# Transformer layer: rotary grouped-query attention, gated feed-forward with scaled weights, two normalisations

A Trainium2 kernel in raw Bass, and a series of changes to it. Each change is traced through the code, then its result is given.

For each of four batches TensorE projects queries, keys and values, VectorE and GpSimd apply the rotary tables, and ScalarE, VectorE and GpSimd split the results into a high and a low part that the sync engine stores to `q_parts` and `k_parts`. Attention then runs over 8 pairs of 4 halves: the parts are loaded into two 64-row groups of `q_sb`, `k_max` and `k_sb`, holding three 16-row high and low products each. `max_block` writes score blocks to a ring of three PSUM banks for the row maxima, whose negated shift enters `scores` through two further rows of `q_sb` against rows of -1 in `k_sb`. The probabilities are multiplied with the values, normalised, projected with `wo`, normalised again and passed through the gated feed-forward. Every engine has its own instruction stream, and counted semaphores alone order them.

## The inputs

The reference program's inputs, by name, type and shape:

~~~text
L0_attn_hidden_states: float32 [4, 1024, 256]
L0_attn_wq: float32 [256, 256]
L0_attn_wk: float32 [256, 64]
L0_attn_wv: float32 [256, 64]
L0_attn_wo: float32 [256, 256]
L0_ffn_gate_w: int32 [1024, 256]
L0_ffn_gate_scale: float32 [1024]
L0_ffn_up_w: int32 [1024, 256]
L0_ffn_up_scale: float32 [1024]
L0_ffn_down_w: int32 [256, 1024]
L0_ffn_down_scale: float32 [256]
~~~

## The kernel

This version passes the check below. Parts that the changes do not touch are left out, as marked.

~~~python
from contextlib import ExitStack
import concourse.bass as bass
from concourse import mybir
B, S, E = 4, 1024, 256
T = B * S
H, HKV, D = 16, 4, 16
G = H // HKV
I = 1024
ZERO_POINT = 128.0
EPS = 1e-5
P = 128
CH = 512
KE = E // P
KI = I // P
HALF = D // 2
PAIRS = B * HKV // 2
UNITS = 2
QH = S // CH
KT = S // P
COMBOS = 3
GROUPS = 2
GROUP = P // GROUPS
ROWS = COMBOS * D
Q_PART, K_PART = (0, 0, 1), (0, 1, 0)
TERMS = 16 * GROUPS * COMBOS
SHIFT = 2
SHIFTS = 16 * GROUPS * SHIFT
QT = CH // P
MAXES = G * QT * QH
RING = MAXES + 1
BANKS = 3
EARLY = 5
MIXED = (0, 1, 3, 4, 6)
PER = UNITS * G * S // P
HALVES = UNITS * QH
STORES = 16 * (G + 1)
QK = 3
PARTS = (2, 4, 7)
LAG = 2
TT = CH // P
fp32 = mybir.dt.float32
f32r = mybir.dt.float32r
i32 = mybir.dt.int32
ALU = mybir.AluOpType
ACT = mybir.ActivationFunctionType
AX = mybir.AxisListType
def layer(nc, x, xT, wq, wk, wv, wo, gate_w, gate_scale, up_w, up_scale, down_w, down_scale,
          cos, sin_q, sin_k, identity, out):
    ctx = ExitStack()
    with ctx:
        def sb(name, shape, dt=fp32, scope=ctx):
            return scope.enter_context(nc.sbuf_tensor(name, shape, dt))
        def sem(name):
            return ctx.enter_context(nc.semaphore(name))
        q_parts = nc.dram_tensor("q_parts", (2, PAIRS, UNITS, G * D, S), fp32).ap()
        k_parts = nc.dram_tensor("k_parts", (2, B * HKV, D, S + CH), fp32).ap()
        sums_d = nc.dram_tensor("sums_d", (UNITS * G, S), fp32).ap()
        inv_d = nc.dram_tensor("inv_d", (UNITS * G, S), fp32).ap()
        v_all = sb("v_all", [P, B * HKV, KT, 2 * D])
        attn = sb("attn", [P, PAIRS, S])
        wo_sb = sb("wo_sb", [P, KE, E])
        wo_h, wo_l = sb("wo_h", [P, KE, E], f32r), sb("wo_l", [P, KE, E], f32r)
        ident = sb("ident", [P, P])
        gate_s, up_s = sb("gate_s", [P, KI]), sb("up_s", [P, KI])
        down_s = sb("down_s", [P, E])
        neg_half = sb("neg_half", [P, TT])
# ... lines 67 to 96 left out
        w_f = sb("w_f", [P, KE * I], fp32, two)
        q_sb = [sb(f"q_sb{k}", [P, G // GROUPS, CH], f32r, two) for k in range(HALVES)]
        k_max = [sb(f"k_max{s}", [P, S + CH], f32r, two) for s in range(UNITS)]
        k_sb = [sb(f"k_sb{s}", [P, S], f32r, two) for s in range(UNITS)]
        v_sb = [sb(f"v_sb{s}", [P, KT, 2 * D], fp32, two) for s in range(UNITS)]
        above = [sb(f"above{c}", [P, CH], fp32, two) for c in range(2)]
        probs = [sb(f"probs{c}", [P, G, CH], fp32, two) for c in range(2)]
        block_max = [sb(f"block_max{c}", [P, MAXES], fp32, two) for c in range(2)]
        row_max = [sb(f"row_max{c}", [P, G * QT], fp32, two) for c in range(2)]
        shift = [sb(f"shift{c}", [G * QT, SHIFT, P], f32r, two) for c in range(2)]
        two.close()
        three = ExitStack()
        attn_h = [sb(f"attn_h{c}", [P, KE, CH], f32r, three) for c in range(2)]
        x_res = [sb(f"x_res{c}", [P, TT, E], fp32, three) for c in range(2)]
        x1T_h, x1T_l = [sb("x1T_h0", [P, KE, CH], f32r, three)], [sb("x1T_l0", [P, KE, CH], f32r, three)]
        x1 = [sb(f"x1_{c}", [P, TT, E], fp32, three) for c in range(2)]
        stats2 = sb("stats2", [P, TT, 6], fp32, three)
        mean_var2 = sb("mean_var2", [P, TT, 2], fp32, three)
        var_eps2 = sb("var_eps2", [P, TT], fp32, three)
        rstd2 = sb("rstd2", [P, TT], fp32, three)
        x1T_h.append(sb("x1T_h1", [P, KE, CH], f32r, three))
        x1T_l.append(sb("x1T_l1", [P, KE, CH], f32r, three))
        silu = [sb(f"silu{c}", [P, CH], fp32, three) for c in range(2)]
        hid = [sb(f"hid{c}", [P, CH], fp32, three) for c in range(2)]
        hid_h, hid_l = sb("hid_h", [P, KI, CH], f32r, three), sb("hid_l", [P, KI, CH], f32r, three)
        y = [v_all[:, TT * c:TT * (c + 1)].rearrange("p u t d -> p u (t d)") for c in range(2)]
        three.close()
        pair_bank = [ctx.enter_context(nc.psum_tensor(f"pair_bank{c}", [P, 2, CH], fp32)) for c in range(2)]
        ring_bank = [ctx.enter_context(nc.psum_tensor(f"ring_bank{c}", [P, CH], fp32)) for c in range(BANKS)]
        pv_bank = ctx.enter_context(nc.psum_tensor("pv_bank", [P, CH], fp32))
        sum_bank = [pv_bank, ring_bank[2]]
        proj_loaded, consts_loaded = sem("proj_loaded"), sem("consts_loaded")
        weights_loaded = sem("weights_loaded")
        x_loaded = [sem(f"x_loaded{c}") for c in range(2)]
        proj_ready, qk_used, v_used = sem("proj_ready"), sem("qk_used"), sem("v_used")
        parts_ready, rot_ready, hi_ready = sem("parts_ready"), sem("rot_ready"), sem("hi_ready")
        lo_ready = [sem(f"lo_ready{j}") for j in range(QK)]
        stored = [sem(f"stored{c}") for c in range(2 * QK)]
        gap_ready, gap_h_ready, gap_l_ready, gap_stored = (sem(n) for n in ("gap_ready", "gap_h_ready", "gap_l_ready", "gap_stored"))
        memsets, cleared = sem("memsets"), sem("cleared")
        q_loaded = [sem(f"q_loaded{k}") for k in range(HALVES)]
        kmax_loaded = [sem(f"kmax_loaded{s}") for s in range(UNITS)]
        kv_loaded = [sem(f"kv_loaded{s}") for s in range(UNITS)]
        shift_loaded = [sem(f"shift_loaded{k}") for k in range(HALVES)]
        scores_ready, probs_ready, pv_done = sem("scores_ready"), sem("probs_ready"), sem("pv_done")
        above_ready = sem("above_ready")
        ring_ready, ring_used, row_max_ready = sem("ring_ready"), sem("ring_used"), sem("row_max_ready")
        shift_h_ready = sem("shift_h_ready")
        pv_copied = sem("pv_copied")
        attn_stored = [sem(f"attn_stored{c}") for c in range(QH)]
        sums_loaded, inv_ready, inv_stored, inv_loaded, norm_done = (sem(n) for n in ("sums_loaded", "inv_ready", "inv_stored", "inv_loaded", "norm_done"))
        raw_loaded, w_cast, w_high, w_split = sem("raw_loaded"), sem("w_cast"), sem("w_high"), sem("w_split")
        low_ready, low_loaded, any_low_ready, use_low_ready = sem("low_ready"), sem("low_loaded"), sem("any_low_ready"), sem("use_low_ready")
        wo_h_ready, wo_split, attn_h_ready = sem("wo_h_ready"), sem("wo_split"), sem("attn_h_ready")
        attn_in_ready, res_loaded = sem("attn_in_ready"), [sem(f"res_loaded{c}") for c in range(2)]
        wo_ready, res_added, stats_ready, mv_ready = sem("wo_ready"), sem("res_added"), sem("stats_ready"), sem("mv_ready")
        eps_added, rstd_ready, x1_ready = sem("eps_added"), sem("rstd_ready"), sem("x1_ready")
        x1T_ready, x1T_h_ready, x1T_l_ready = sem("x1T_ready"), sem("x1T_h_ready"), sem("x1T_l_ready")
        gu_ready, silu_ready, hid_ready, hid_h_ready, hid_l_ready = sem("gu_ready"), sem("silu_ready"), sem("hid_ready"), sem("hid_h_ready"), sem("hid_l_ready")
        down_ready, scaled, sum_ready = sem("down_ready"), sem("scaled"), sem("sum_ready")
        stats2_ready, mv2_ready, eps2_added, rstd2_ready, y_ready = sem("stats2_ready"), sem("mv2_ready"), sem("eps2_added"), sem("rstd2_ready"), sem("y_ready")
        out_stored = [sem(f"out_stored{c}") for c in range(2)]
        xT_v = xT.rearrange("(k p) t -> p k t", p=P)
        x_v = x.rearrange("(c t p) e -> c p t e", p=P, t=TT)
        out_v = out.rearrange("(c t p) e -> c p t e", p=P, t=TT)
        def paired(half, t, r):
            return half < 2 or (r == 0 and t in MIXED)
        def blocks(half, t):
            return [(r, (2 if paired(half, t, r) else 0) if i == 0 else 1) for i in range(2) for r in range(GROUPS)]
        by_act, places, splits = [], {}, {}
        def place(key, act):
            places[key] = len(by_act)
            by_act.append(act)
# ... lines 170 to 176 left out
        def taken(pos):
            part = by_act[:pos + 1]
            return (above_ready, sum(part)) if by_act[pos] else (ring_used, len(part) - sum(part))
        def taken_through(key):
            pos = places[key]
            return ring_used, pos + 1 - sum(by_act[:pos + 1])
        last_reader = {}
        for (half, e), pos in places.items():
            if e != "split" and by_act[pos]:
                last_reader[taken(pos)[1]] = taken(places[half, e + GROUPS])
        def max_pair(t):
            return t % QT, t // QT
        def stores(slot):
            return 16 * 2 * (1 if slot % QK < 2 else 2)
        def each(n, body):
            for i in range(n):
                body(i, i == 0, i == n - 1)
        block = ctx.enter_context(nc.Block())
        @block.sync
        def _(sp):
            def load_q(pair, k):
                s, qh = k // QH, k % QH
                for r in range(GROUPS):
                    for combo in range(COMBOS):
                        src = q_parts[Q_PART[combo], pair, s].rearrange("(j r) t -> r j t", r=D)
                        row = r * GROUP + combo * D
                        sp.dma_start(q_sb[k][row:row + D].bitcast(fp32), src[:, 2 * r:2 * r + 2, qh * CH:(qh + 1) * CH]).then_inc(q_loaded[k], 16)
            def load_k(dst, pair, s, done):
                for r in range(GROUPS):
                    for combo in range(COMBOS):
                        row = r * GROUP + combo * D
                        part = k_parts[K_PART[combo], 2 * pair + s]
                        sp.dma_start(dst[s][row:row + D].bitcast(fp32), part if dst is k_max else part[:, 0:S]).then_inc(done[s], 16)
            def load_kv(pair, s):
                load_k(k_sb, pair, s, kv_loaded)
                sp.dma_start(v_sb[s][:], v_all[:, 2 * pair + s]).then_inc(kv_loaded[s], 16)
            def load_x(b, c):
                sp.dma_start(x_in[c][:], xT_v[:, :, bass.ds(b * S + c * CH, CH)]).then_inc(x_loaded[c], 16)
            load_x(0, 0)
            for dst, src in ((wq_sb, wq), (wk_sb, wk), (wv_sb, wv)):
                sp.dma_start(dst[:], src.rearrange("(k p) n -> p k n", p=P)).then_inc(proj_loaded, 16)
            for dst, src in ((cos_sb, cos), (sinq_sb, sin_q), (sink_sb, sin_k)):
                sp.dma_start(dst[:], src).then_inc(consts_loaded, 16)
            load_x(0, 1)
            for dst, src in ((ident, identity), (wo_sb, wo.rearrange("(k p) n -> p k n", p=P)), (gate_s, gate_scale),
                             (up_s, up_scale), (down_s, down_scale)):
                sp.dma_start(dst[:], src).then_inc(weights_loaded, 16)
            def projections(b, first, last):
                if last:
                    for slot in range(2 * QK):
                        sp.wait_ge(stored[slot], stores(slot))
                    sp.wait_ge(gap_stored, 64)
                    sp.wait_ge(v_used, 2)
                    sp.wait_ge(memsets, 18)
                    load_k(k_max, 0, 0, kmax_loaded)
                    for k in range(QH):
                        load_q(0, k)
                    load_kv(0, 0)
                    load_k(k_max, 0, 1, kmax_loaded)
                    load_q(0, QH)
                for c in range(2):
                    cols = slice(c * CH, (c + 1) * CH)
                    if not last:
                        sp.wait_ge(proj_ready, 8 * b + 4 * c + 4)
                        load_x(b + 1, c)
                    for j in range(QK):
                        slot = QK * c + j
                        for part, buf, ready, count in ((0, high, hi_ready, 2 * QK * b + slot + 1), (1, low, lo_ready[j], 2 * b + c + 1)):
                            sp.wait_ge(ready, count)
                            if j < 2:
                                dst = q_parts[part, bass.ds(2 * b, 2)].rearrange("q s (j r) t -> (q s j) r t", r=D)
                                sp.dma_start(dst[:, j * HALF:(j + 1) * HALF, cols], buf[slot][:].bitcast(fp32)).then_inc(stored[slot], 16)
                            else:
                                dst = k_parts[part, bass.ds(HKV * b, HKV)]
                                for half in range(2):
                                    src = buf[slot][half * 32:half * 32 + 32, :]
                                    sp.dma_start(dst[:, half * HALF:(half + 1) * HALF, cols], src.bitcast(fp32)).then_inc(stored[slot], 16)
                store_gap(b)
            def store_gap(b):
                for part, buf, ready in ((0, gap_h, gap_h_ready), (1, gap_l, gap_l_ready)):
                    sp.wait_ge(ready, b + 1)
                    dst = k_parts[part, bass.ds(HKV * b, HKV)]
                    for half in range(2):
                        sp.dma_start(dst[:, half * HALF:(half + 1) * HALF, S:S + CH], buf[half * 32:half * 32 + 32, :].bitcast(fp32)).then_inc(gap_stored, 16)
            each(B, projections)
            for slot in range(2 * QK):
                sp.wait_ge(stored[slot], stores(slot) * B)
            sp.wait_ge(gap_stored, 64 * B)
            sp.wait_ge(v_used, 2 * B)
            def store_pv(pair, k):
                s, qh = k // QH, k % QH
                cols = slice(qh * CH, (qh + 1) * CH)
                sp.wait_ge(pv_copied, HALVES * pair + k + 1)
                for j in range(G):
                    rows = slice(s * 64 + j * D, s * 64 + (j + 1) * D)
                    sp.dma_start(attn[rows, pair, cols], pv_sb[qh][32 * j:32 * j + D, :]).then_inc(attn_stored[qh], 16)
                sp.dma_start(sums_d[s * G:(s + 1) * G, cols], pv_sb[qh][D::2 * D, :]).then_inc(attn_stored[qh], 16)
            def load_sums(pair):
                for c in range(QH):
                    sp.wait_ge(attn_stored[c], 2 * STORES * pair + 2 * STORES)
                sp.dma_start(sums[:], sums_d.rearrange("h (i u) -> (h i) u", u=PER)).then_inc(sums_loaded, 16)
# ... lines 278 to 285 left out
            def load_shift(pair, k, split):
                sp.wait_ge(*split)
                for r in range(GROUPS):
                    heads = G // GROUPS * QT
                    for o in range(SHIFT):
                        row = r * GROUP + ROWS + o
                        dst = q_sb[k][row:row + 1].rearrange("o j (q p) -> o (j q) p", p=P)
                        sp.dma_start(dst.bitcast(fp32), shift[k % 2][r * heads:(r + 1) * heads, o, :].bitcast(fp32)).then_inc(shift_loaded[k], 16)
            load_shift(0, 0, taken_through((0, "split")))
            def attention(p, first, last):
                for k in range(HALVES):
# ... lines 297 to 304 left out
                    if k == 0:
                        if not last:
                            sp.wait_ge(*taken_through((n + 1, MAXES - 1)))
                            load_k(k_max, p + 1, 0, kmax_loaded)
                        if not first:
                            sp.wait_ge(pv_done, 8 * n)
                        load_kv(p, 1)
                    if k == QH and not last:
                        sp.wait_ge(pv_done, 8 * n)
                        load_kv(p + 1, 0)
                        sp.wait_ge(*taken_through((n + 1, MAXES - 1)))
                        load_k(k_max, p + 1, 1, kmax_loaded)
                    if k == 1 and not first:
                        sp.wait_ge(sums_loaded, 16 * p)
# ... lines 319 to 328 left out
                    if k == HALVES - 1 and last:
                        sp.wait_ge(low_ready, 3)
                        sp.dma_start(low_row[:].rearrange("o (p n) -> o p n", n=3), low_max[:]).then_inc(low_loaded, 16)
                    if k < HALVES - 1:
                        load_shift(p, k + 1, taken_through((n + 1, "split")))
                    elif not last:
                        load_shift(p + 1, 0, taken_through((n + 1, "split")))
            each(PAIRS, attention)
            store_pv(PAIRS - 1, HALVES - 1)
            load_sums(PAIRS - 1)
            spread_inverses(PAIRS - 1)
            def store_y(m, c, count):
                sp.wait_ge(y_ready, count)
                sp.dma_start(out_v[m], y[c][:]).then_inc(out_stored[c], 16)
            def ffn(b, first, last):
                for c in range(2):
                    m = 2 * b + c
                    if not last:
                        sp.wait_ge(x1_ready, TT * m + TT)
                        sp.dma_start(x_res[c][:], x_v[m + 2]).then_inc(res_loaded[c], 16)
                    if not (first and c == 0):
                        store_y(m - 1, 1 - c, TT * m)
            each(B, ffn)
            store_y(2 * B - 1, 1, 2 * B * TT)
            for c in range(2):
                sp.wait_ge(out_stored[c], 16 * B)
        @block.gpsimd
        def _(pool):
            pool.memset(v_all[:, :, :, D:2 * D], 1.0).then_inc(memsets, 1)
            pool.memset(neg_half[:], -0.5).then_inc(memsets, 1)
            pool.wait_ge(memsets, 2)
            for s in range(UNITS):
                for r in range(GROUPS):
                    upper = slice(r * GROUP + GROUP // 2, (r + 1) * GROUP)
                    pool.memset(k_sb[s][upper].bitcast(fp32), -1.0).then_inc(memsets, 1)
                    pool.memset(k_max[s][upper].bitcast(fp32), 0.0).then_inc(memsets, 1)
            for k in range(HALVES):
                for r in range(GROUPS):
                    upper = slice(r * GROUP + GROUP // 2, (r + 1) * GROUP)
                    pool.memset(q_sb[k][upper].bitcast(fp32), 0.0).then_inc(memsets, 1)
            pool.wait_ge(memsets, 18)
            def low_part(n, slot, j, guard):
                rows = P if j < 2 else HKV * D
                if guard is not None:
                    pool.wait_ge(*guard)
                pool.wait_ge(hi_ready, n + 1)
                src = rotated[j] if j < 2 else rotated_k[slot // QK]
                pool.tensor_tensor(low[slot][0:rows], src[0:rows], high[slot][0:rows].bitcast(fp32), ALU.subtract).then_inc(lo_ready[j], 1)
            def projections(b, first, last):
                for c in range(2):
                    for j in range(QK):
                        n = 2 * QK * b + QK * c + j
                        slot = QK * c + j
                        rows = P if j < 2 else HKV * D
                        pool.wait_ge(parts_ready, PARTS[-1] * (2 * b + c) + PARTS[j])
                        if not (first and c == 0):
                            pool.wait_ge(lo_ready[j], 2 * b + c)
                        if j == QK - 1 and not first:
                            pool.wait_ge(gap_ready, b)
                        dst = rotated[j] if j < 2 else rotated_k[c]
                        pool.tensor_tensor(dst[0:rows], by_cos[slot % 2][0:rows], by_sin[slot % 2][0:rows],
                                           ALU.add if j else ALU.subtract).then_inc(rot_ready, 1)
                        if j == 0 and c:
                            low_part(n - 1, QK - 1, QK - 1, None if first else (stored[QK - 1], stores(QK - 1) * b))
                        if j == 0 and c == 0 and not first:
                            low_part(n - 1, 2 * QK - 1, QK - 1, None)
                        if j == 2:
                            low_part(n - 1, slot - 1, 1, None if first else (stored[slot - 1], stores(slot - 1) * b))
                if not first:
                    pool.wait_ge(stored[2 * QK - 1], stores(QK - 1) * b)
            each(B, projections)
            low_part(2 * QK * B - 1, 2 * QK - 1, QK - 1, None)
            for slot in range(2 * QK):
                pool.wait_ge(stored[slot], stores(slot) * B)
# ... lines 403 to 418 left out
            def normalize(p, first, last):
                for c in range(QH):
                    pool.wait_ge(attn_stored[c], 2 * STORES * p + 2 * STORES)
                pool.wait_ge(inv_loaded, 16 * UNITS * G * (p + 1))
                pool.tensor_tensor(attn[:, p, :], attn[:, p, :], inv_rows[:], ALU.mult).then_inc(norm_done, 1)
            def rsqrt(count, ve, r, added, done):
                pool.wait_ge(added, count)
                pool.tensor_tensor(r[:], ve[:], neg_half[:], ALU.pow).then_inc(done, 1)
# ... lines 427 to 447 left out
        def _(dve):
            dve.wait_ge(consts_loaded, 16 * 3)
            def projections(b, first, last):
                for c in range(2):
                    cols = slice(c * CH, (c + 1) * CH)
                    for j in range(QK):
                        n = 2 * QK * b + QK * c + j
# ... lines 455 to 457 left out
                        if j < 2:
                            dve.wait_ge(proj_ready, 8 * b + 4 * c + 2)
                            if not (first and QK * c + j < 2):
                                dve.wait_ge(rot_ready, n - 1)
                            dve.tensor_tensor(by_cos[slot][:], pair_bank[c][:, j, :], cos_sb[:, cols], ALU.mult).then_inc(parts_ready, 1)
                            dve.tensor_tensor(by_sin[slot][:], pair_bank[c][:, 1 - j, :], sinq_sb[:, cols], ALU.mult).then_inc(parts_ready, 1)
                        else:
                            rows, mid = HKV * D, HKV * HALF
                            src = ring_bank[c][0:rows, :]
                            dve.wait_ge(proj_ready, 8 * b + 4 * c + 3)
                            dve.wait_ge(rot_ready, n - 1)
                            dve.tensor_tensor(by_cos[slot][0:rows], src, cos_sb[0:rows, cols], ALU.mult).then_inc(parts_ready, 1)
                            dve.tensor_tensor(by_sin[slot][0:mid], src[mid:rows], sink_sb[mid:rows, cols], ALU.mult).then_inc(parts_ready, 1)
                            dve.tensor_tensor(by_sin[slot][mid:rows], src[0:mid], sink_sb[0:mid, cols], ALU.mult).then_inc(parts_ready, 1)
                        if j == QK - 1:
                            if not first:
# ... lines 474 to 476 left out
            def key_gap(b):
                dve.wait_ge(rot_ready, 2 * QK * (b + 1))
                if b:
                    dve.wait_ge(gap_stored, 64 * b)
                dve.tensor_tensor(gap[:], rotated_k[0][0:HKV * D], rotated_k[1][0:HKV * D], ALU.subtract).then_inc(gap_ready, 1)
                dve.wait_ge(gap_h_ready, b + 1)
                dve.tensor_tensor(gap_l[:], gap[:], gap_h[:].bitcast(fp32), ALU.subtract).then_inc(gap_l_ready, 1)
# ... lines 484 to 488 left out
            def entry(key):
                dve.wait_ge(ring_ready, places[key] + 1)
                return ring_bank[places[key] % BANKS]
            def take_max(half, e):
# ... lines 493 to 497 left out
                qt, i = max_pair(t)
                col = ((GROUPS * r + i) * QT + qt) * QH + kind
                if paired(half, t, r):
                    sem_above, count = taken(places[half, e - GROUPS])
                    dve.wait_ge(sem_above, count)
                    buf = above[(count - 1) % 2]
# ... lines 504 to 507 left out
            def row_maxima(half):
                dve.wait_ge(*taken_through((half, MAXES - 1)))
                dve.tensor_reduce(row_max[half % 2][:], block_max[half % 2][:].rearrange("p (r k) -> p r k", k=QH), AX.X, ALU.max).then_inc(row_max_ready, 1)
            def split_shift(bank, half, index, guard):
                if guard is not None:
                    dve.wait_ge(*guard)
                dve.tensor_copy(shift[half % 2][:, 0, :], bank[0:G * QT, 0:P]).then_inc(shift_h_ready, 1)
                dve.wait_ge(shift_h_ready, index + 1)
                dve.tensor_tensor(shift[half % 2][:, 1, :], bank[0:G * QT, 0:P], shift[half % 2][:, 0, :].bitcast(fp32), ALU.subtract).then_inc(ring_used, 1)
# ... lines 517 to 539 left out
            def invert(pair, done):
                dve.wait_ge(sums_loaded, 16 * done)
                if not (isinstance(done, int) and done == 1):
                    dve.wait_ge(inv_stored, 16 * (done - 1))
                dve.reciprocal(inv_sums[:], sums[:]).then_inc(inv_ready, 1)
# ... lines 545 to 549 left out
            def bn_stats(src, st, ready):
                for t in range(TT):
                    dve.bn_stats(st[:, t, :], src[:, t, :]).then_inc(ready, 1)
            def bn_aggregate(m, st, st_ready, mv, ready, ve, added):
                dve.wait_ge(st_ready, TT * m + TT)
                dve.memset(wait_carrier[:], 0.0)
                for t in range(TT):
                    dve.bn_aggr(mv[:, t, :], st[:, t, :]).then_inc(ready, 1)
                dve.wait_ge(ready, TT * m + TT)
                dve.tensor_scalar(ve[:], mv[:, :, 1], EPS, None, ALU.add).then_inc(added, 1)
            def apply_norm(m, src, dst, mv, r, ready, done):
                dve.wait_ge(ready, m + 1)
                for t in range(TT):
                    dve.tensor_scalar(dst[:, t, :], src[:, t, :], mv[:, t, 0:1], r[:, t:t + 1], ALU.subtract, ALU.mult).then_inc(done, 1)
            def add_residual(m, c):
                dve.wait_ge(res_loaded[c], 8 * (m - c) + 16)
                for h in range(2):
                    dve.wait_ge(wo_ready, 2 * m + h + 1)
                    part = x_res[c][:, 2 * h:2 * h + 2, :].rearrange("p t e -> p (t e)")
                    dve.tensor_tensor(part, ring_bank[h][:], part, ALU.add).then_inc(res_added, 1)
            def norm1_stats(m, c):
                dve.wait_ge(res_added, 2 * m + 2)
                bn_stats(x_res[c], stats, stats_ready)
            def norm1_aggregate(m):
                bn_aggregate(m, stats, stats_ready, mean_var, mv_ready, var_eps, eps_added)
            def norm1_apply(m, c):
                apply_norm(m, x_res[c], x1[c], mean_var, rstd, rstd_ready, x1_ready)
            def split_x1T(m, c):
                for k in range(KE):
                    dve.wait_ge(x1T_h_ready, 2 * m + k + 1)
                    dve.tensor_tensor(x1T_l[c][:, k, :], ring_bank[k][:], x1T_h[c][:, k, :].bitcast(fp32), ALU.subtract).then_inc(x1T_l_ready, 1)
# ... lines 581 to 588 left out
            def scale_down(m, c, fresh, count):
                if not fresh:
                    dve.wait_ge(out_stored[c], count)
                for t in range(TT):
                    dve.wait_ge(down_ready, 2 * m + t // 2 + 1)
                    dve.tensor_tensor(y[c][:, t, :], sum_bank[t // 2][:, (t % 2) * E:(t % 2 + 1) * E], down_s[:], ALU.mult).then_inc(scaled, 1)
            def add_x1(m, c):
                flat = y[c][:].rearrange("p t e -> p (t e)")
                dve.wait_ge(scaled, TT * m + TT)
                dve.tensor_tensor(flat, flat, x1[c][:].rearrange("p t e -> p (t e)"), ALU.add).then_inc(sum_ready, 1)
            def norm2_stats(m, c):
                dve.wait_ge(sum_ready, m + 1)
                bn_stats(y[c], stats2, stats2_ready)
            def norm2_aggregate(m):
                bn_aggregate(m, stats2, stats2_ready, mean_var2, mv2_ready, var_eps2, eps2_added)
            def norm2_apply(m, c):
                apply_norm(m, y[c], y[c], mean_var2, rstd2, rstd2_ready, y_ready)
# ... lines 606 to 668 left out
        def _(act):
            def projections(b, first, last):
                for c in range(2):
                    for j in range(QK):
                        n = 2 * QK * b + QK * c + j
                        slot = QK * c + j
                        rows = P if j < 2 else HKV * D
                        act.wait_ge(rot_ready, n + 1)
                        if not first:
                            act.wait_ge(stored[slot], stores(slot) * b)
                        src = rotated[j] if j < 2 else rotated_k[c]
                        act.activation(high[slot][0:rows], src[0:rows], ACT.Copy).then_inc(hi_ready, 1)
                        if j == 1 and c == 0 and not first:
                            gap_high(b - 1)
                        if j == 1:
                            act.wait_ge(proj_ready, 8 * b + 4 * c + 4)
                            act.wait_ge(memsets, 1)
                            dst = v_all[:, bass.ds(HKV * b, HKV), c * TT:(c + 1) * TT, 0:D].rearrange("p h t d -> p t h d")
                            act.activation(dst, sum_bank[c][:, 0:TT * HKV * D].rearrange("p (t h d) -> p t h d", t=TT, h=HKV), ACT.Copy).then_inc(v_used, 1)
            def gap_high(b):
                act.wait_ge(gap_ready, b + 1)
                if b:
                    act.wait_ge(gap_stored, 64 * b)
                act.activation(gap_h[:], gap[:], ACT.Copy).then_inc(gap_h_ready, 1)
# ... lines 693 to 707 left out
            def split_x1T(m, c):
                for k in range(KE):
                    act.wait_ge(x1T_ready, 2 * m + k + 1)
                    act.activation(x1T_h[c][:, k, :], ring_bank[k][:], ACT.Copy).then_inc(x1T_h_ready, 1)
            def copy_pv(n, k, guard):
                act.wait_ge(pv_done, 8 * n + 8)
                if guard is not None:
                    act.wait_ge(*guard)
                act.activation(pv_sb[k % QH][:], pv_bank[:], ACT.Copy).then_inc(pv_copied, 1)
# ... lines 717 to 737 left out
            def hid_high(n, it):
                act.wait_ge(hid_ready, n + 1)
                act.activation(hid_h[:, it, :], hid[it % 2][:], ACT.Copy).then_inc(hid_h_ready, 1)
# ... lines 741 to 749 left out
                        if it:
                            hid_high(n - 1, it - 1)
                        elif not (first and c == 0):
                            act.wait_ge(down_ready, 2 * m)
                        if it == 5 and not (last and c == 1):
                            split_x1T(m + 1, 1 - c)
                    hid_high(KI * m + KI - 1, KI - 1)
            each(B, ffn)
        @block.tensor
        def _(pe):
            pe.wait_ge(proj_loaded, 16 * 3)
            def projections(b, first, last):
                for c in range(2):
                    pe.wait_ge(x_loaded[c], 16 * b + 16)
                    for j in range(QK):
                        if not first:
                            pe.wait_ge(parts_ready, PARTS[-1] * (2 * b + c - 2) + (PARTS[1] if j < 2 else PARTS[2]))
                        dst = pair_bank[c][:, j, :] if j < 2 else ring_bank[c][0:HKV * D, :]
                        w = wq_sb[:, :, j * P:(j + 1) * P] if j < 2 else wk_sb[:]
                        for k in range(KE):
                            ins = pe.matmul(dst, w[:, k, :], x_in[c][:, k, :], start=(k == 0), stop=(k == KE - 1))
                        ins.then_inc(proj_ready, 1)
                    if not first:
                        pe.wait_ge(v_used, 2 * b + c - 1)
                    for t in range(TT):
                        for k in range(KE):
                            ins = pe.matmul(sum_bank[c][:, t * HKV * D:(t + 1) * HKV * D], x_in[c][:, k, t * P:(t + 1) * P], wv_sb[:, k, :],
                                            start=(k == 0), stop=(k == KE - 1))
                    ins.then_inc(proj_ready, 1)
            each(B, projections)
            pe.wait_ge(parts_ready, PARTS[-1] * 2 * B)
            pe.wait_ge(v_used, 2 * B)
            pe.wait_ge(weights_loaded, 16 * 5)
            pe.wait_ge(memsets, 18)
            def free_bank(key):
                pos = places[key]
                if pos >= BANKS:
                    pe.wait_ge(*taken(pos - BANKS))
                return ring_bank[pos % BANKS]
            def max_block(half, e):
                bank = free_bank((half, e))
                k, t = half % HALVES, e // 4
                qt, i = max_pair(t)
                r, kind = blocks(half, t)[e % 4]
                rows = slice(r * GROUP, (r + 1) * GROUP)
                pe.matmul(bank[:], q_sb[k][rows, i, qt * P:(qt + 1) * P], k_max[k // QH][rows, kind * CH:(kind + 1) * CH],
                          start=True, stop=True).then_inc(ring_ready, 1)
            def transpose_max(half):
                pe.wait_ge(row_max_ready, half + 1)
                bank = free_bank((half, "split"))
                pe.transpose(bank[0:G * QT, 0:P], row_max[half % 2][:], ident[:]).then_inc(ring_ready, 1)
            for k in range(2):
                pe.wait_ge(q_loaded[k], TERMS)
                if k == 0:
                    pe.wait_ge(kmax_loaded[0], TERMS)
                for e in range(MAXES):
                    if (k, e) == (1, EARLY):
                        transpose_max(0)
                    max_block(k, e)
            def pv(g, n, k, t, first_use):
                s = k // QH
                if t == 0 and not first_use:
                    pe.wait_ge(pv_copied, n)
                for j in range(G):
                    ins = pe.matmul(pv_bank[32 * j:32 * j + 2 * D, :], v_sb[s][:, t, :], probs[t % 2][:, 2 * (j % 2) + j // 2, :],
                                    start=(t == 0), stop=(t == KT - 1))
                ins.then_inc(pv_done, 1)
            def project_out(m, c, fresh):
                pe.wait_ge(attn_in_ready, 2 * m + 2)
                if fresh:
                    pe.wait_ge(wo_split, 1)
                    pe.wait_ge(*taken_through((HALVES * PAIRS - 1, "split")))
                for h in range(2):
                    if not fresh:
                        pe.wait_ge(x1T_l_ready, 2 * m - 1 + h)
                    for t in (2 * h, 2 * h + 1):
                        terms = [(v, w, k) for v, w in ((attn_h, wo_h), (attn_l, wo_h), (attn_h, wo_l)) for k in range(KE)]
                        for q, (v, w, k) in enumerate(terms):
                            ins = pe.matmul(ring_bank[h][:, (t % 2) * E:(t % 2 + 1) * E], v[c][:, k, t * P:(t + 1) * P], w[:, k, :],
                                            start=(q == 0), stop=(q == len(terms) - 1))
                    ins.then_inc(wo_ready, 1)
            def transpose_x1(m, c):
                pe.wait_ge(x1_ready, TT * m + TT)
                for k in range(KE):
                    for t in range(TT):
                        ins = pe.transpose(ring_bank[k][:, t * P:(t + 1) * P], x1[c][:, t, k * P:(k + 1) * P], ident[:])
                    ins.then_inc(x1T_ready, 1)
            def attention(p, first, last):
                for k in range(HALVES):
                    n = HALVES * p + k
                    s = k // QH
                    more = not (last and k >= HALVES - 2)
                    nxt = not (last and k == HALVES - 1)
                    x = (k + 2) % HALVES
                    for t in range(KT):
                        g = KT * n + t
                        if t == 0:
                            pe.wait_ge(shift_loaded[k], SHIFTS * p + SHIFTS)
                            if k % QH == 0:
                                pe.wait_ge(kv_loaded[s], (TERMS + 16) * (p + 1))
                        if t == 0 and more:
                            pe.wait_ge(q_loaded[x], TERMS * p + (TERMS if k < 2 else 2 * TERMS))
                            if k % QH == 0:
                                pe.wait_ge(kmax_loaded[x // QH], TERMS * p + (TERMS if k < 2 else 2 * TERMS))
                        def scores(pr):
                            if not (first and k == 0 and t == 0):
                                pe.wait_ge(probs_ready, 2 * g + pr - 1)
                            for r in range(GROUPS):
                                rows = slice(r * GROUP, (r + 1) * GROUP)
                                ins = pe.matmul(pair_bank[pr][:, r, :], k_sb[s][rows, t * P:(t + 1) * P], q_sb[k][rows, pr, :],
                                                start=True, stop=True)
                            ins.then_inc(scores_ready, 1)
                        def maxima(i):
                            if more:
                                max_block(n + 2, 4 * t + i)
                        maxima(0)
                        scores(0)
                        if t == 1 and nxt:
                            transpose_max(n + 1)
                        maxima(1)
                        scores(1)
                        maxima(2)
                        if not (first and k == 0 and t == 0):
                            pe.wait_ge(probs_ready, 2 * g)
                            if t:
                                pv(g - 1, n, k, t - 1, first and k == 0)
                            else:
                                pv(g - 1, n - 1, (k - 1) % HALVES, KT - 1, True)
                        maxima(3)
                        if last and k == HALVES - 1:
                            if t == 0:
                                project_out(0, 0, True)
                            if t == KT - 3:
                                transpose_x1(0, 0)
            each(PAIRS, attention)
            last_g = KT * HALVES * PAIRS - 1
            pe.wait_ge(probs_ready, 2 * last_g + 2)
            pv(last_g, HALVES * PAIRS - 1, HALVES - 1, KT - 1, True)
            project_out(1, 1, False)
            pe.wait_ge(w_split, 3)
            def feed_forward(low_weights):
                def gate_up(m, c, it, fresh):
# ... lines 892 to 935 left out
def rope_tables(np):
    inv = (1.0 / np.float32(10000.0) ** (np.arange(0, D, 2, dtype=np.float32) / np.float32(D))).astype(np.float32)
    angle = np.arange(S, dtype=np.float32)[:, None] * inv[None, :]
    return np.cos(angle).T.astype(np.float32), np.sin(angle).T.astype(np.float32)
def kernel(**inputs):
# ... lines 941 to 947 left out
    arrays = {
# ... lines 949 to 960 left out
        "cos": np.tile(cos, (P // HALF, 1)),
        "sin_q": np.tile(sin, (P // HALF, 1)),
        "sin_k": np.concatenate([np.tile(sin, (HKV, 1)), np.tile(-sin, (HKV, 1))]),
# ... lines 964 to 967 left out
    args = [nc.dram_tensor(n, v.shape, mybir.dt.from_np(v.dtype), kind="ExternalInput").ap() for n, v in arrays.items()]
    out = nc.dram_tensor("out", (T, E), fp32, kind="ExternalOutput").ap()
# ... lines 970 to 973 left out
~~~

## The check

Each version is built for the chip and then run in the instruction-level simulator with its race detector on. The run must end, and the outputs must be finite and agree with the reference within bounds. A version can fail by a data race (a PSUM bank conflict among them), a semaphore race, a deadlock, NaN or inf, wrong values, a read of memory that it has not written, or a refusal by the build. The simulator fills memory that was never written with NaN and refuses most reads of bytes that still belong to an earlier tile.

## Change 1, to the kernel above

This one passes the check and is taken as given; a later change starts from it.

~~~diff
--- before.py
+++ after.py
@@ -30,7 +30,7 @@
 RING = MAXES + 1
 BANKS = 3
 EARLY = 5
-MIXED = (0, 1, 3, 4, 6)
+MIXED = ()
 PER = UNITS * G * S // P
 HALVES = UNITS * QH
 STORES = 16 * (G + 1)
~~~

## Change 2, on top of change 1

~~~diff
--- before.py
+++ after.py
@@ -359,14 +359,8 @@
             pool.wait_ge(memsets, 2)
             for s in range(UNITS):
                 for r in range(GROUPS):
-                    upper = slice(r * GROUP + GROUP // 2, (r + 1) * GROUP)
-                    pool.memset(k_sb[s][upper].bitcast(fp32), -1.0).then_inc(memsets, 1)
-                    pool.memset(k_max[s][upper].bitcast(fp32), 0.0).then_inc(memsets, 1)
-            for k in range(HALVES):
-                for r in range(GROUPS):
-                    upper = slice(r * GROUP + GROUP // 2, (r + 1) * GROUP)
-                    pool.memset(q_sb[k][upper].bitcast(fp32), 0.0).then_inc(memsets, 1)
-            pool.wait_ge(memsets, 18)
+                    pool.memset(k_sb[s][r * GROUP + GROUP // 2:(r + 1) * GROUP].bitcast(fp32), -1.0).then_inc(memsets, 1)
+            pool.wait_ge(memsets, 6)
             def low_part(n, slot, j, guard):
                 rows = P if j < 2 else HKV * D
                 if guard is not None:
~~~

The change removes the memsets of the upper rows of `k_max` and `q_sb`, keeps those of `k_sb`, and lowers the GpSimd wait on `memsets` to 6. Two things are to be checked: whether every row of `q_sb` and `k_max` that `max_block` reads has been written, and whether every remaining wait on `memsets` asks for a count that the increments reach.

`max_block` takes `rows = slice(r * GROUP, (r + 1) * GROUP)`, 64 rows per group, from `q_sb` and `k_max`. `load_q` and `load_k` write three combos of `D` = 16 rows, 48 in all, and `load_shift` adds rows 48 and 49 of `q_sb`. The deleted memsets covered rows 32 to 63. Rows 48 to 63 of `k_max` and 50 to 63 of `q_sb` thus lose their writer, which is a fault if the matmul is ever reached.

GpSimd now adds to `memsets` once for `v_all`, once for `neg_half` and once for each of 2 * 2 slices of `k_sb`: 6. Its own wait for 6 passes. The sync engine, in batch 3, stands at `sp.wait_ge(memsets, 18)` before `load_k(k_max, 0, 0, kmax_loaded)`, and TensorE stands at `pe.wait_ge(memsets, 18)` before its first `max_block`. Both lack twelve increments.

Batch 3's stores are not issued, so GpSimd halts at `pool.wait_ge(stored[slot], stores(slot) * B)`. VectorE halts in `entry` on `ring_ready`. The kernel deadlocks before any unwritten row is read.

Verdict: it deadlocks.

Result: the version deadlocked.

~~~text
DeadlockException: Deadlock detected!
simulate(): machine quiescent with 7 timeline(s) still parked — deadlock:
  The program has branches, so an instruction said to be still to come may never run.
  Core 0: SP is stuck at I-188 (DMACopy, kernel.py:209): memsets (Sem124) is 6 and must be >= 18. Everything found on this core that adds to it has run; PL I-1207 (Memset, kernel.py:362) is the last in program order.
  Core 0: PE is stuck at I-6808 (EventSemaphore, just before kernel.py:789): memsets (Sem124) is 6 and must be >= 18. Everything found on this core that adds to it has run; PL I-1207 (Memset, kernel.py:362) is the last in program order.
[cut]
~~~

## Change 3, to the kernel above

~~~diff
--- before.py
+++ after.py
@@ -227,7 +227,7 @@
                         sp.wait_ge(stored[slot], stores(slot))
                     sp.wait_ge(gap_stored, 64)
                     sp.wait_ge(v_used, 2)
-                    sp.wait_ge(memsets, 18)
+                    sp.wait_ge(memsets, 6)
                     load_k(k_max, 0, 0, kmax_loaded)
                     for k in range(QH):
                         load_q(0, k)
@@ -359,14 +359,8 @@
             pool.wait_ge(memsets, 2)
             for s in range(UNITS):
                 for r in range(GROUPS):
-                    upper = slice(r * GROUP + GROUP // 2, (r + 1) * GROUP)
-                    pool.memset(k_sb[s][upper].bitcast(fp32), -1.0).then_inc(memsets, 1)
-                    pool.memset(k_max[s][upper].bitcast(fp32), 0.0).then_inc(memsets, 1)
-            for k in range(HALVES):
-                for r in range(GROUPS):
-                    upper = slice(r * GROUP + GROUP // 2, (r + 1) * GROUP)
-                    pool.memset(q_sb[k][upper].bitcast(fp32), 0.0).then_inc(memsets, 1)
-            pool.wait_ge(memsets, 18)
+                    pool.memset(k_sb[s][r * GROUP + GROUP // 2:(r + 1) * GROUP].bitcast(fp32), -1.0).then_inc(memsets, 1)
+            pool.wait_ge(memsets, 6)
             def low_part(n, slot, j, guard):
                 rows = P if j < 2 else HKV * D
                 if guard is not None:
@@ -780,7 +774,7 @@
             pe.wait_ge(parts_ready, PARTS[-1] * 2 * B)
             pe.wait_ge(v_used, 2 * B)
             pe.wait_ge(weights_loaded, 16 * 5)
-            pe.wait_ge(memsets, 18)
+            pe.wait_ge(memsets, 6)
             def free_bank(key):
                 pos = places[key]
                 if pos >= BANKS:
@@ -791,7 +785,7 @@
                 k, t = half % HALVES, e // 4
                 qt, i = max_pair(t)
                 r, kind = blocks(half, t)[e % 4]
-                rows = slice(r * GROUP, (r + 1) * GROUP)
+                rows = slice(r * GROUP, r * GROUP + ROWS)
                 pe.matmul(bank[:], q_sb[k][rows, i, qt * P:(qt + 1) * P], k_max[k // QH][rows, kind * CH:(kind + 1) * CH],
                           start=True, stop=True).then_inc(ring_ready, 1)
             def transpose_max(half):
@@ -855,7 +849,7 @@
                             if not (first and k == 0 and t == 0):
                                 pe.wait_ge(probs_ready, 2 * g + pr - 1)
                             for r in range(GROUPS):
-                                rows = slice(r * GROUP, (r + 1) * GROUP)
+                                rows = slice(r * GROUP, r * GROUP + ROWS + SHIFT)
                                 ins = pe.matmul(pair_bank[pr][:, r, :], k_sb[s][rows, t * P:(t + 1) * P], q_sb[k][rows, pr, :],
                                                 start=True, stop=True)
                             ins.then_inc(scores_ready, 1)
~~~

The change drops the memsets of `k_max` and `q_sb`, lowers the `memsets` waits to 6, and narrows the matmul rows to `ROWS` in `max_block` and `ROWS + SHIFT` in `scores`. Two things are to be checked: whether each row these matmuls read is written beforehand, and whether a `memsets` count of 6 covers every memset that the later loads and matmuls depend on.

`load_q` and `load_k` write rows `r * GROUP + combo * D` onward, 16 rows for each of three combos, so rows 0 to 47 of each group are filled. Six DMAs of 16 make `TERMS` = 96, the count TensorE awaits on `q_loaded` and `kmax_loaded`. `max_block` reads exactly `ROWS` = 48. `scores` reads 50: in `q_sb` rows 48 and 49 come from `load_shift`, whose four DMAs give the awaited `SHIFTS` = 64, and in `k_sb` the same rows hold -1.0 from the memset of rows 32 to 63. Every row read has a writer ordered before it. The rows left out were zero in `k_max` from 48 on and in `q_sb` from 50 on, so the sums keep every term.

The remaining memsets are `v_all`, `neg_half` and 2 * 2 slices of `k_sb`, one increment each: 2 + 4 = 6. A count of 6 is reached only when all have completed. The sync engine waits for it before `load_kv` overwrites rows 32 to 47 of `k_sb`, and TensorE waits for it before its first `max_block`.

Verdict: it passes the check.

Result: the version passed the check.

## Change 4, to the kernel above

~~~diff
--- before.py
+++ after.py
@@ -227,7 +227,7 @@
                         sp.wait_ge(stored[slot], stores(slot))
                     sp.wait_ge(gap_stored, 64)
                     sp.wait_ge(v_used, 2)
-                    sp.wait_ge(memsets, 18)
+                    sp.wait_ge(memsets, 6)
                     load_k(k_max, 0, 0, kmax_loaded)
                     for k in range(QH):
                         load_q(0, k)
@@ -791,7 +791,7 @@
                 k, t = half % HALVES, e // 4
                 qt, i = max_pair(t)
                 r, kind = blocks(half, t)[e % 4]
-                rows = slice(r * GROUP, (r + 1) * GROUP)
+                rows = slice(r * GROUP, r * GROUP + ROWS)
                 pe.matmul(bank[:], q_sb[k][rows, i, qt * P:(qt + 1) * P], k_max[k // QH][rows, kind * CH:(kind + 1) * CH],
                           start=True, stop=True).then_inc(ring_ready, 1)
             def transpose_max(half):
~~~

The change lowers the sync engine's wait on `memsets` from 18 to 6 and narrows the rows in `max_block` to the first `ROWS` of each group. Two things are to be checked: whether those rows of `q_sb` and `k_max` hold every term of the maxima, and whether all memsets of `q_sb`, `k_max` and `k_sb` are ordered before the loads that overwrite their rows.

`load_q` and `load_k` place three combos of 16 rows at `r * GROUP + combo * D`, pairing high with high, high with low and low with high by `Q_PART` and `K_PART`. That is 48 rows, exactly `ROWS`. Rows 48 to 63 of `k_max` hold the memset's 0.0, so the rows no longer read added nothing to any maximum.

GpSimd still issues 2 + 8 + 8 = 18 memsets, and those on rows 32 to 63 overlap the loads' rows 32 to 47. The sync engine's own wait covers only 6. Its loads, however, are issued in batch 3. In batch 0 it waited on `lo_ready[1]` and `lo_ready[2]` before it stored those `low` parts. GpSimd raises these two in `low_part`, whose calls follow `pool.wait_ge(memsets, 18)` in its stream.

As the Trainium skill's "GPSIMD Engine Reference" states, an instruction completes when its writes have landed in SBUF. All 18 memsets are therefore done before the first increment of either, and so before any of the batch 3 loads. TensorE keeps `pe.wait_ge(memsets, 18)`, and the rows that no load overwrites, from 48 on in `k_sb` and from 50 on in `q_sb`, still hold their memset values when `scores` reads them.

Verdict: it passes the check.

Result: the version passed the check.
